# A change to a kernel

A Trainium2 kernel in raw Bass. Each change is traced through the code before it is run; then its result is given, and at the end why.

## The inputs

From the reference program:

~~~python
kernel_name = 'mk_seq_preln_d1_jaxref_r8_48a0a1'
_drawn_inputs = setup_inputs
def setup_inputs(seed: int=0):
    np.random.seed(seed)
    _w = jnp.asarray
    def _L0_attn_setup():
        import jax, jax.numpy as jnp
        import numpy as np
        D = 128
        H = 16
        HD = D // H
        B = 2
        T = 256
        def _apply_rotary(x, rope):
            x1, x2 = (x[..., ::2], x[..., 1::2])
            sin, cos = (rope[..., ::2], rope[..., 1::2])
            return jnp.concatenate([x1 * cos - x2 * sin, x1 * sin + x2 * cos], axis=-1)
        key = jax.random.key(seed)
        k0, k1, k2 = jax.random.split(key, 3)
        s = 1.0 / np.sqrt(D)
        return {'x': jax.random.normal(k0, (B, T, D), dtype=jnp.float32), 'qkv_w': jax.random.normal(k1, (D, 3 * D), dtype=jnp.float32) * s, 'qkv_b': jnp.zeros((3 * D,), dtype=jnp.float32), 'out_w': jax.random.normal(k2, (D, D), dtype=jnp.float32) * s, 'out_b': jnp.zeros((D,), dtype=jnp.float32)}
    _L0_attn_in = _L0_attn_setup()
    def _L0_ffn_setup():
        import jax, jax.numpy as jnp
        import numpy as np
        B, N, D = (4, 256, 128)
        SPARSITY = 0.01
        key = jax.random.key(seed)
        k1, k2, k3 = jax.random.split(key, 3)
        x = jax.random.normal(k1, (B, N, D), dtype=jnp.float32)
        spatial = jax.random.normal(k2, (D, D), dtype=jnp.float32) * 0.02
        freq = jnp.fft.fft(spatial, axis=-1)
        k = int(D * SPARSITY)
        mag = jnp.abs(freq)
        kth = jax.lax.top_k(mag, k)[0][:, -1:]
        w_sparse = jnp.where(mag >= kth, freq, 0.0 + 0j)
        bias = jax.random.normal(k3, (D,), dtype=jnp.float32) * 0.01
        return {'x': x, 'w_freq_real': jnp.real(w_sparse).astype(jnp.float32), 'w_freq_imag': jnp.imag(w_sparse).astype(jnp.float32), 'bias': bias}
    _L0_ffn_in = _L0_ffn_setup()
    _d = {'L0_attn_x': _L0_attn_in['x'], 'L0_attn_qkv_w': _L0_attn_in['qkv_w'], 'L0_attn_qkv_b': _L0_attn_in['qkv_b'], 'L0_attn_out_w': _L0_attn_in['out_w'], 'L0_attn_out_b': _L0_attn_in['out_b'], 'L0_ffn_w_freq_real': _L0_ffn_in['w_freq_real'], 'L0_ffn_w_freq_imag': _L0_ffn_in['w_freq_imag'], 'L0_ffn_bias': _L0_ffn_in['bias']}
    _x0 = _d['L0_attn_x']
    _d['L0_attn_x'] = jax.random.normal(jax.random.fold_in(jax.random.key(seed), 1), (4, 1024, 128), dtype=_x0.dtype)
    del _x0
    return _d
def setup_inputs(seed=0):
    import zlib
    import numpy as np
    out = dict(_drawn_inputs(seed))
    spreads = {'L0_attn_qkv_b': (0.0, 0.1), 'L0_attn_out_b': (0.0, 0.1)}
    factors = {'L0_ffn_bias': 6.33}
    for name, (base, spread) in spreads.items():
        noise = np.random.default_rng([zlib.crc32(name.encode()), seed]).standard_normal(out[name].shape)
        drawn = base * np.exp(spread * noise) if base else spread * noise
        out[name] = jnp.asarray(drawn.astype(out[name].dtype))
    for name, factor in factors.items():
        out[name] = (out[name] * factor).astype(out[name].dtype)
    return out
~~~

## The kernel

This version passes the check below. Parts that the changes do not touch are left out, as marked.

~~~python
from contextlib import ExitStack
import concourse.bass as bass
from concourse import mybir
F32 = mybir.dt.float32
BF16 = mybir.dt.bfloat16
ACT = mybir.ActivationFunctionType
ALU = mybir.AluOpType
AX_X = mybir.AxisListType.X
P = 128
B, T, D = 4, 1024, 128
H, HD = 16, 8
HPG = 4
HG = H // HPG
G = B * HG
TILES = T // P
HALF = 512
HT = HALF // P
PARTS = 3
PR = PARTS * HD
KROWS = PARTS * PR
MROW = 96
SROWS = MROW + PARTS
VC = HD + 1
EPS = 1e-5
SCALE = float(HD) ** -0.5
NEG = -1e38
STEPS = []
for half in range(2):
# ... lines 29 to 31 left out
NS = len(STEPS)
UNITS = []
for s, (_, _, _, w, _) in enumerate(STEPS):
    UNITS += [(s, 0, 4)] if 2 * w <= HALF else [(s, 0, 2), (s, 2, 2)]
NU = len(UNITS)
UNITS_OF = [[n for n, u in enumerate(UNITS) if u[0] == s] for s in range(NS)]
DIAG = [n for n, u in enumerate(UNITS) if STEPS[u[0]][4]]
ND = len(DIAG)
LEAD = 2
RING = 8
HALF_END = [HT - 1, NS - 1]
assert NU % 2 == 0 and 2 * NU % RING == 0
MUNITS = []
# ... lines 45 to 55 left out
NM = len(MUNITS)
M_END = [sum(1 for m in MUNITS if m[0] == 0), NM]
assert NM % 2 == 0
_cost = [m[3] * m[5] + P // 2 for m in MUNITS]
M_AT = [0]
# ... lines 61 to 66 left out
def _ring_order(last):
    order = []
    for s in range(NS):
        if not last:
            order += [("max", m) for m in range(M_AT[s], M_AT[s + 1])]
        order += [("turned maxima", 1)] * (s == 0) + [("turned outputs", 0)] * (s == A_T0)
        if not last:
            order += [("turned maxima", 0)] * (s == M_T0)
        order += [("turned outputs", 1)] * (s == NS - 1)
    return {use: n for n, use in enumerate(order)}
NRING = 3
AT_RING = _ring_order(False)
AT_RING_LAST = _ring_order(True)
RING_USES = len(AT_RING)
RING_FIRST = NM + 1
assert RING_USES % NRING == 0 and RING_FIRST % NRING == 0
FIRST_POS = {m: m if m < M_END[0] else m + 1 for m in range(NM)}
def build(nc, x, w_qkv, b_qk, b_v, w_out, b_out, w_re, w_im, b_ffn,
          rope_c, rope_s, dft_c, dft_s, dft_ns, ident_in, identb_in, mask_in, pad_in, q_scr, k_scr, out):
    with ExitStack() as ctx:
        def sb(name, shape, dt=F32):
            return ctx.enter_context(nc.sbuf_tensor(name, shape, dt))
        def sem(name):
            return ctx.enter_context(nc.semaphore(name))
# ... lines 91 to 93 left out
        bvw = sb("bvw", [P, D])
        wo = sb("wo", [P, D])
        bo = sb("bo", [P, D])
        bf = sb("bf", [P, D])
        wr = sb("wr", [P, D])
        wi = sb("wi", [P, D])
        tc = sb("tc", [P, T])
        ts = sb("ts", [P, T])
        dc = sb("dc", [P, D])
        dsn = sb("dsn", [P, D])
        dns = sb("dns", [P, D])
        ident = sb("ident", [P, P])
        identb = sb("identb", [P, P], BF16)
        mask = sb("mask", [P, P], BF16)
        a12 = sb("a12", [P, 2, D])
        mffn = sb("mffn", [P, D])
        xs = sb("xs", [P, B * TILES, D])
# ... lines 111 to 117 left out
        parts = sb("parts", [P, 2, 2, PARTS, HALF], BF16)
# ... lines 119 to 128 left out
        rden = sb("rden", [P, 2, HT, HPG])
        st3 = sb("st3", [P, TILES, 6])
        mv3 = sb("mv3", [P, TILES, 2])
        mean3 = sb("mean3", [P, B * TILES])
        rs3 = sb("rs3", [P, B * TILES])
        prod = [[pr[:, 2 * half + qk] for qk in range(2)] for half in range(2)]
        rest = [[pr[:, 4 + half, qk, :] for qk in range(2)] for half in range(2)]
        at, aT, yn, ynT = ([pr[:, 2 * n + half, 0, :] for half in range(2)] for n in range(4))
        res = [pr[:, half, 1, :] for half in range(2)]
        ps = ctx.enter_context(nc.psum_tensor("ps", [P, 8, HALF], F32))
        S_BANK = [0, 2]
        PV_BANK = 6
        RING_BANK = [4, 5, 7]
        x_in = sem("x_in")
        consts_in = sem("consts_in")
        zeroed = sem("zeroed")
        ffn_a = sem("ffn_a")
        ffn_a_out = sem("ffn_a_out")
        ffn_m = sem("ffn_m")
# ... lines 148 to 159 left out
        rest_done = sem("rest_done")
        part2_done = sem("part2_done")
# ... lines 162 to 170 left out
        exp_done = sem("exp_done")
# ... lines 172 to 180 left out
        var3_done = sem("var3_done")
        std3_done = sem("std3_done")
        yn_done = sem("yn_done")
        y_turned = sem("y_turned")
        ynT_done = sem("ynT_done")
# ... lines 186 to 189 left out
        part1_done = sem("part1_done")
        v_read = sem("v_read")
        bias_done = sem("bias_done")
        bias_row = sem("bias_row")
        bias_ready = sem("bias_ready")
# ... lines 195 to 198 left out
        EARLY, LATE = 6, 12
# ... lines 200 to 203 left out
        def _(sp):
# ... lines 205 to 223 left out
            def load_q(g, u, half):
                for rep in range(PARTS):
                    dst = qb[rep * PR:(rep + 1) * PR, u, half].rearrange("r e t -> r (e t)")
                    src = q_rows[g, half] if isinstance(g, int) else \
                        q_rows[bass.ds(g, 1), half].rearrange("o r t -> (o r) t")
                    sp.dma_start(dst, src).then_inc(q_in[u][half], 16)
            def load_k(g, u, half):
                rows = k_rows[g, half] if isinstance(g, int) else \
                    k_rows[bass.ds(g, 1), half].rearrange("o r t -> (o r) t")
                for rep in range(PARTS):
                    cut = PR - rep * HD
                    base = rep * PR
                    whole = kb[:, u, half].rearrange("r e t -> r (e t)")
                    sp.dma_start(whole[base:base + cut], rows[rep * HD:PR]).then_inc(k_in[u][half], 16)
                    if rep:
                        sp.dma_start(whole[base + cut:base + PR], rows[0:rep * HD]).then_inc(k_in[u][half], 16)
            def store_parts(b):
                for half in range(2):
                    for qk, scr in ((0, q_scr), (1, k_scr)):
                        sp.wait_ge(part2_done, 4 * b + 2 * half + qk + 1)
                        for part in range(PARTS):
                            dst = scr[bass.ds(b, 1), :, half, part].rearrange("o g r t -> (o g) r t")
                            src = parts[:, half, qk, part, :]
                            sp.dma_start(dst, src).then_inc(parts_out[half], 16)
            store_parts(0)
            for half in range(2):
                sp.wait_ge(parts_out[half], 16 * 2 * PARTS + 16)
            for u in range(2):
                for half in range(2):
                    load_q(u, u, half)
                    load_k(u, u, half)
            with sp.Fori(1, B) as b:
                store_parts(b)
            for half in range(2):
                sp.wait_ge(parts_out[half], 16 * 2 * PARTS * B + 16)
            def max_rows_to(count, u, half):
                sp.wait_ge(ring_read, count)
                dst = qb[MROW:MROW + PARTS, u, half].rearrange("r e (a q) -> r (e a) q", q=P)
                sp.dma_start(dst, mT[:, half, :]).then_inc(m_in[half], 16)
            max_rows_to(M_END[0] + 1, 0, 0)
            def sp_group(i, u, last):
                g = i * 2 + u
                pos = AT_RING_LAST if last and u == 1 else AT_RING
# ... lines 267 to 285 left out
            with sp.Fori(0, B) as b:
                for half in range(2):
                    sp.wait_ge(res_done, 2 * b + half + 1)
                    dst = o_v[:, bass.ds(b, 1), half * HT:(half + 1) * HT, :].rearrange("p o t d -> p (o t) d")
                    sp.dma_start(dst, res[half].rearrange("p (t d) -> p t d", d=D)).then_inc(stored[half], 16)
            for half in range(2):
                sp.wait_ge(stored[half], 16 * B + 16)
        @block.gpsimd
        def _(pool):
            pool.memset(vres[:].rearrange("p g (n c) -> p g n c", c=VC)[:, :, :, HD:VC], 1.0)
            pool.memset(vpad[:, :, :, :, VC:].rearrange("p u t e c -> p (u t e) c"), 0.0)
            pool.memset(mcut[:].bitcast(F32), 0.0).then_inc(zeroed, 1)
            with pool.Fori(0, B) as b:
                for half in range(2):
                    k = 2 * b + half
                    for qk in range(2):
                        pool.wait_ge(proj_read, 4 * k + 2 * qk + 2)
                        pool.tensor_tensor(prod[half][qk][:, 0], prod[half][qk][:, 0], prod[half][qk][:, 1],
                                           ALU.add).then_inc(rot_done, 1)
                    for qk in range(2):
                        pool.wait_ge(part0_done, 2 * k + qk + 1)
                        pool.tensor_tensor(rest[half][qk], prod[half][qk][:, 0], parts[:, half, qk, 0, :],
                                           ALU.subtract).then_inc(rest_done, 1)
            chain = [0]
            def done(ins):
                chain[0] += 1
                ins.then_inc(pool_step, 1)
                return chain[0]
            def cut_max(before, half, max_count):
                at0 = chain[0]
                def own(ins):
                    n = done(ins) - at0
                    pool.wait_ge(pool_step, before + n)
                pool.wait_ge((ring_read, max_joined)[half], max_count)
                m = negm[:, half, :]
                if half == 0:
                    src = mpart[:, 0, 0].rearrange("p e q -> p (e q)")
                else:
                    src = m
                n = HPG * HT
                pool.sem_inc(pool_gate)
                cut = [mcut[:, half, a * n:(a + 1) * n] for a in range(PARTS)]
                own(pool.tensor_copy(cut[0], src))
                own(pool.tensor_tensor(mrest[:, half, :], src, cut[0], ALU.subtract))
                pool.sem_inc(pool_gate)
                own(pool.tensor_copy(cut[1], mrest[:, half, :]))
                pool.tensor_tensor(cut[2], mrest[:, half, :], cut[1], ALU.subtract).then_inc(mcut_done, 1)
            def copy_v(g, u):
                pool.sem_inc(pool_gate)
                src = vres[:, g, :] if isinstance(g, int) else vres[:, bass.ds(g, 1), :].rearrange("p o f -> p (o f)")
                pool.tensor_copy(vpad[:, u, :, :, 0:VC].rearrange("p t e c -> p (t e) c"),
                                 src.rearrange("p (n c) -> p n c", c=VC)).then_inc(v_ready, 1)
            def diagonal(i, u, s):
                for n in UNITS_OF[s]:
                    _, _, heads = UNITS[n]
                    w = STEPS[s][3]
                    pool.wait_ge(exp_done, i * (2 * NU) + NU * u + n + 1)
                    pool.sem_inc(pool_gate)
                    at_slot = pr[:, (NU * u + n) % RING]
                    if heads == 2:
                        view, pat = at_slot[:, :, 0:P], [[0, 2], [1, P]]
                    else:
                        view = at_slot[:, :, 0:2 * w].rearrange("p a (c q) -> p a c q", c=2)[:, :, :, 0:P]
                        pat = [[0, 2], [0, 2], [1, P]]
                    pool.affine_select(out=view, in_=view, compare_op=ALU.is_ge, fill=0.0, base=0,
                                       pattern=pat, channel_multiplier=-1).then_inc(diag_done, 1)
            pool.wait_ge(v_read, 2 * B)
            pool.wait_ge(bias_ready, 1)
            copy_v(0, 0)
            cut_max(0, 0, M_END[0])
            for s in range(LEAD):
                diagonal(0, 0, s)
            def add_out_bias(g):
                n = B * TILES // G
                rows = xs[:, bass.ds(g * n, n), :]
                pool.tensor_tensor(rows, rows, bo[:].rearrange("p (o d) -> p o d", o=1).to_broadcast([P, n, D]), ALU.add)
            def pool_group(i, u, last):
                end = last and u == 1
                g = i * 2 + u
# ... lines 365 to 367 left out
                if not end:
                    cut_max(i * (2 * 6) + 6 + 6 * u, 0, i * (2 * RING_USES) + RING_USES * u + RING_FIRST
                            + AT_RING["max", M_END[0] - 1] + 1)
                    pool.wait_ge(pv_done, i * (2 * NS) + NS * u + NS)
                    copy_v(g + 1, 1 - u)
                add_out_bias(g)
# ... lines 374 to 391 left out
        def _(pe):
# ... lines 393 to 397 left out
            def turn_tokens(b):
                for half in range(2):
                    pe.wait_ge(xn_done, 2 * b + half + 1)
                    for t in range(HT):
                        mm = pe.transpose(ps[:, 6 + half, t * P:(t + 1) * P], xn[:, half, t, :], ident[:])
                    mm.then_inc(xnT_turned, 1)
            def project(b, half):
                k = 2 * b + half
                pe.wait_ge(xnT_done, k + 1)
                if not (isinstance(k, int) and k == 0):
                    pe.wait_ge(proj_read, 4 * k)
                for j in range(4):
                    pe.matmul(ps[:, 1 + j, :], wq[:, j, :], xnT[:, half, :],
                              start=True, stop=True).then_inc(proj_done, 1)
                if not (isinstance(k, int) and k == 0):
                    pe.wait_ge(v_read, k)
                for t in range(HT):
                    mm = pe.matmul(ps[:, 5, t * P:(t + 1) * P], xnT[:, half, t * P:(t + 1) * P], wq[:, 4, :],
                                   start=(t == 0), stop=True, skip_group_check=True)
                mm.then_inc(proj_done, 1)
            turn_tokens(0)
            project(0, 0)
# ... lines 420 to 423 left out
            project(B - 1, 1)
            pe.wait_ge(late_in, 16 * LATE)
            pe.wait_ge(proj_read, 4 * 2 * B)
            pe.matmul(ps[:, 0, 0:D], wr[:], dc[:], start=True, stop=False)
            pe.matmul(ps[:, 0, 0:D], wi[:], dsn[:], start=False, stop=True)
            pe.matmul(ps[:, 1, 0:D], wi[:], dc[:], start=True, stop=False)
            pe.matmul(ps[:, 1, 0:D], wr[:], dns[:], start=False, stop=True).then_inc(ffn_a, 1)
            pe.wait_ge(ffn_a_out, 1)
            pe.matmul(ps[:, 2, 0:D], a12[:, 0, :], dc[:], start=True, stop=False)
            pe.matmul(ps[:, 2, 0:D], a12[:, 1, :], dns[:], start=False, stop=True).then_inc(ffn_m, 1)
            pe.wait_ge(bias_done, 1)
            pe.matmul(ps[:, 3, 0:D], bvw[:], wo[:], start=True, stop=True).then_inc(bias_row, 1)
            def ring_bank(base, pos):
                if not (isinstance(base, int) and base + pos < NRING):
                    pe.wait_ge(ring_read, base + (pos - NRING + 1))
                return RING_BANK[pos % NRING]
            def max_scores(u, m, base, pos):
                half, qt, h0, heads, k0, w, diag, _ = MUNITS[m]
                bank = ring_bank(base, pos)
                for n in range(heads):
                    mm = pe.matmul(ps[:, bank, n * w:(n + 1) * w],
                                   qb[0:MROW, u, half, h0 + n, qt * P:(qt + 1) * P],
                                   kb[0:MROW, u, k0 // HALF, h0 + n, 0:w],
                                   start=(n == 0), stop=not diag, skip_group_check=True)
                if diag:
                    for n in range(heads):
                        mm = pe.matmul(ps[:, bank, (n + 1) * w - P:(n + 1) * w], identb[:], mask[:],
                                       start=False, stop=True, skip_group_check=True)
                mm.then_inc(ring_filled, 1)
            def wait_operands(i, u, half):
                pe.wait_ge(q_in[u][half], i * 48 + 48)
                pe.wait_ge(k_in[u][half], i * 80 + 80)
            def turn_max(base, pos, cuts, half):
                pe.wait_ge(mcut_done, cuts)
                bank = ring_bank(base, pos)
                pe.transpose(ps[:, bank, :].bitcast(BF16)[:, 0:P], mcut[:, half, :], identb[:]).then_inc(ring_filled, 1)
# ... lines 460 to 493 left out
            def turn_out(i, u, half, base, pos):
                pe.wait_ge(oraw_done, i * 4 + 2 * u + half + 3)
                bank = ring_bank(base, pos)
                for t in range(HT):
                    mm = pe.transpose(ps[:, bank, t * P:(t + 1) * P], oraw[:, half, t * P:(t + 1) * P], ident[:])
                mm.then_inc(ring_filled, 1)
            pe.wait_ge(zeroed, 1)
            for half in range(2):
                wait_operands(0, 0, half)
                for m in range(M_END[half - 1] if half else 0, M_END[half]):
                    max_scores(0, m, 0, FIRST_POS[m])
                if half == 0:
                    turn_max(0, M_END[0], 1, 0)
            pe.wait_ge(ffn_m_out, 1)
            pe.wait_ge(bias_ready, 1)
            pe.wait_ge(m_in[0], 16)
            for s in range(LEAD):
                for n in UNITS_OF[s]:
                    scores(0, 0, n)
            def pe_group(i, u, last):
                end = last and u == 1
                nxt = (i, 1) if u == 0 else (i + 1, 0)
                pos = AT_RING_LAST if end else AT_RING
                base = i * (2 * RING_USES) + RING_USES * u + RING_FIRST
                for s in range(NS):
                    a = s + LEAD
                    if a < NS:
                        if a == HT:
                            pe.wait_ge(m_in[1], i * 32 + 16 * u + 32)
                        units = [(i, u, n) for n in UNITS_OF[a]]
                    elif not end:
                        if a == NS:
                            pe.wait_ge(m_in[0], i * 32 + 16 * u + 32)
                        units = [(*nxt, n) for n in UNITS_OF[a - NS]]
                    else:
                        units = []
                    maxima = [] if end else list(range(M_AT[s], M_AT[s + 1]))
                    def some_maxima(count):
                        for m in maxima[:count]:
                            if m == 0:
                                wait_operands(*nxt, 0)
                            if m == M_END[0]:
                                wait_operands(*nxt, 1)
                            max_scores(1 - u, m, base, pos["max", m])
                        del maxima[:count]
                    if s in HALF_END:
                        value_step(i, u, s)
                    for n in units:
                        some_maxima(1)
                        scores(*n)
                    if s not in HALF_END:
                        some_maxima(1)
                        value_step(i, u, s)
                    some_maxima(NM)
                    if s == 0:
                        turn_max(base, pos["turned maxima", 1], i * 4 + 2 * u + 2, 1)
                    if s == A_T0:
                        turn_out(i, u, 0, base, pos["turned outputs", 0])
                    if s == M_T0 and not end:
                        turn_max(base, pos["turned maxima", 0], i * 4 + 2 * u + 3, 0)
                    if s == NS - 1:
                        turn_out(i, u, 1, base, pos["turned outputs", 1])
            with pe.Fori(0, G // 2 - 1) as i:
                for u in range(2):
                    pe_group(i, u, False)
            for u in range(2):
                pe_group(G // 2 - 1, u, True)
            pe.wait_ge(exp_done, NU * G)
            with pe.Fori(0, B) as b:
                for half in range(2):
                    pe.wait_ge(at_done, 2 * b + half + 1)
                    for t in range(HT):
                        mm = pe.transpose(ps[:, half, t * P:(t + 1) * P], at[half][:, t * P:(t + 1) * P], ident[:])
                    mm.then_inc(a_turned, 1)
                for half in range(2):
                    pe.wait_ge(aT_done, 2 * b + half + 1)
                    pe.wait_ge(out_proj_read, 2 * b + half + 1)
                    for t in range(HT):
                        mm = pe.matmul(ps[:, 2 + half, t * P:(t + 1) * P], aT[half][:, t * P:(t + 1) * P], wo[:],
                                       start=(t == 0), stop=True, skip_group_check=True)
                    mm.then_inc(out_proj_done, 1)
            with pe.Fori(0, B) as b:
                for half in range(2):
                    pe.wait_ge(yn_done, 2 * b + half + 1)
                    for t in range(HT):
                        mm = pe.transpose(ps[:, half, t * P:(t + 1) * P], yn[half][:, t * P:(t + 1) * P], ident[:])
                    mm.then_inc(y_turned, 1)
                for half in range(2):
                    pe.wait_ge(ynT_done, 2 * b + half + 1)
                    pe.wait_ge(ffn_read, 2 * b + half + 1)
                    for t in range(HT):
                        mm = pe.matmul(ps[:, 4 + half, t * P:(t + 1) * P], ynT[half][:, t * P:(t + 1) * P], mffn[:],
                                       start=(t == 0), stop=True, skip_group_check=True)
                    mm.then_inc(ffn_done, 1)
        @block.scalar
        def _(act):
            def root(b):
                act.wait_ge(var_done, b + 1)
                act.activation(rstd[:], rstd[:], ACT.Sqrt).then_inc(std_done, 1)
            def tokens_out(b):
                for half in range(2):
                    act.wait_ge(xnT_turned, 2 * b + half + 1)
                    act.copy(xnT[:, half, :], ps[:, 6 + half, :]).then_inc(xnT_done, 1)
            def values_out(b, half):
                act.wait_ge(proj_done, 5 * (2 * b + half) + 5)
                act.sem_inc(act_gate)
                for t in range(HT):
                    dst = vres[:, bass.ds(b * HG, HG), :].rearrange("p g (t e c) -> p g t e c", e=HPG, c=VC)[
                        :, :, half * HT + t, :, 0:HD]
                    ins = act.copy(dst, ps[:, 5, t * P:(t + 1) * P].rearrange("p (g e c) -> p g e c", e=HPG, c=HD))
                ins.then_inc(v_read, 1)
# ... lines 605 to 667 left out
            act.wait_ge(ring_read, RING_FIRST + RING_USES * (G - 1) + len(AT_RING_LAST))
            def outputs_in(b):
                for half in range(2):
                    if not (isinstance(b, int) and b == 0):
                        act.wait_ge(a_turned, 2 * b + half - 1)
                        act.sem_inc(act_gate)
                    src = attn[:, bass.ds(b * HG, HG), half * HT:(half + 1) * HT, :] if not isinstance(b, int) else \
                        attn[:, b * HG:(b + 1) * HG, half * HT:(half + 1) * HT, :]
                    act.copy(at[half].rearrange("p (t g c) -> p g t c", g=HG, t=HT), src).then_inc(at_done, 1)
            def turned_out(b):
                for half in range(2):
                    act.wait_ge(a_turned, 2 * b + half + 1)
                    act.copy(aT[half], ps[:, half, :]).then_inc(aT_done, 1)
            outputs_in(0)
            with act.Fori(0, B - 1) as b:
                turned_out(b)
                outputs_in(b + 1)
            turned_out(B - 1)
            act.wait_ge(var3_done, B)
            act.activation(rs3[:], rs3[:], ACT.Sqrt).then_inc(std3_done, 1)
            with act.Fori(0, B) as b:
                for half in range(2):
                    act.wait_ge(y_turned, 2 * b + half + 1)
                    act.copy(ynT[half], ps[:, half, :]).then_inc(ynT_done, 1)
        @block.vector
        def _(dve):
            def own(ins, count):
                ins.then_inc(dve_step, 1)
                dve.wait_ge(dve_step, count)
            def stats(b):
                dve.wait_ge(x_in, 16 * b + 16)
                dve.sem_inc(dve_gate)
                for t in range(TILES):
                    ins = dve.bn_stats(st[:, t, :], xs[:, bass.ds(b * TILES + t, 1), :].rearrange("p o d -> p (o d)"))
                own(ins, 3 * b + 1)
                dve.sem_inc(dve_gate)
                for t in range(TILES):
                    ins = dve.bn_aggr(mv[:, t, :], st[:, t, :])
                own(ins, 3 * b + 2)
                dve.tensor_scalar(rstd[:], mv[:, :, 1], EPS, None, ALU.add).then_inc(var_done, 1)
            def norm(b):
                dve.wait_ge(std_done, b + 1)
                own(dve.reciprocal(rstd[:], rstd[:]), 3 * b + 3)
                for half in range(2):
                    for t in range(HT):
                        j = half * HT + t
                        ins = dve.tensor_scalar(xn[:, half, t, :],
                                                xs[:, bass.ds(b * TILES + j, 1), :].rearrange("p o d -> p (o d)"),
                                                mv[:, j, 0:1], rstd[:, j:j + 1], ALU.subtract, ALU.mult)
                    ins.then_inc(xn_done, 1)
            def rotate(b, half):
                k = 2 * b + half
                for j in range(4):
                    dve.wait_ge(proj_done, 5 * k + j + 1)
                    dve.scalar_tensor_tensor(out=prod[half][j // 2][:, j % 2], in0=ps[:, 1 + j, :],
                                             scalar=bq[:, j:j + 1],
                                             in1=(tc, ts)[j % 2][:, half * HALF:(half + 1) * HALF],
                                             op0=ALU.add, op1=ALU.mult).then_inc(proj_read, 1)
            def batch(b, last):
                rotate(b, 0)
                if not last:
                    stats(b + 1)
                rotate(b, 1)
                if not last:
                    norm(b + 1)
                for half in range(2):
                    for qk in range(2):
                        dve.wait_ge(part1_done, 4 * b + 2 * half + qk + 1)
                        dve.tensor_tensor(parts[:, half, qk, 2, :], rest[half][qk], parts[:, half, qk, 1, :],
                                          ALU.subtract).then_inc(part2_done, 1)
            stats(0)
            norm(0)
            dve.wait_ge(consts_in, 16 * EARLY)
            with dve.Fori(0, B - 1) as b:
                batch(b, False)
            batch(B - 1, True)
            n1 = 3 * B
            def take_max(m, base, pos):
                half, qt, h0, heads, _, w, _, which = MUNITS[m]
                dve.wait_ge(ring_filled, base + (pos + 1))
                dve.tensor_reduce(mpart[:, half, which, h0:h0 + heads, qt],
                                  ps[:, RING_BANK[pos % NRING], 0:heads * w].rearrange("p (e k) -> p e k", e=heads),
                                  AX_X, ALU.max, negate=True).then_inc(ring_read, 1)
                if m == NM - 1:
                    dve.wait_ge(ring_read, base + (pos + 1))
                    dve.tensor_tensor(negm[:, 1, :], mpart[:, 1, 0].rearrange("p e q -> p (e q)"),
                                      mpart[:, 1, 1].rearrange("p e q -> p (e q)"), ALU.min).then_inc(max_joined, 1)
            def max_row_out(base, pos, half, rows):
                dve.wait_ge(ring_filled, base + (pos + 1))
                if rows is not None:
                    dve.wait_ge(m_in[half], rows)
                n = PARTS * HPG * HT
                dve.tensor_copy(mT[:, half, :],
                                ps[0:n, RING_BANK[pos % NRING], :].bitcast(BF16)[:, 0:P]).then_inc(ring_read, 1)
            def outputs(i, u, half, base, pos, own_count):
                dve.wait_ge(ring_filled, base + (pos + 1))
                o = ps[:, RING_BANK[pos % NRING], :].rearrange("p (t e c) -> p t e c", t=HT, c=32)
                own(dve.reciprocal(rden[:, half], o[:, :, :, HD]), own_count)
                g = i * 2 + u
                dst = attn[:, bass.ds(g, 1), half * HT:(half + 1) * HT, :] if not isinstance(g, int) else \
                    attn[:, g:g + 1, half * HT:(half + 1) * HT, :]
                dst = dst.rearrange("p o t (e c) -> p (o t) e c", c=HD)
                dve.tensor_tensor(dst, o[:, :, :, 0:HD],
                                  rden[:, half].rearrange("p t (e o) -> p t e o", o=1).to_broadcast([P, HT, HPG, HD]),
                                  ALU.mult).then_inc(ring_read, 1)
            dve.wait_ge(bias_row, 1)
            dve.tensor_tensor(bo[:], bo[:], ps[:, 3, 0:D], ALU.add).then_inc(bias_ready, 1)
            for m in range(NM):
                if m == M_END[0]:
                    max_row_out(0, M_END[0], 0, None)
                take_max(m, 0, FIRST_POS[m])
            def dve_group(i, u, last):
                end = last and u == 1
                pos = AT_RING_LAST if end else AT_RING
                base = i * (2 * RING_USES) + RING_USES * u + RING_FIRST
                for s in range(NS):
                    if not end:
                        for m in range(M_AT[s], M_AT[s + 1]):
                            take_max(m, base, pos["max", m])
                    if s == 0:
                        max_row_out(base, pos["turned maxima", 1], 1, i * 32 + 16 * u + 16)
                    if s == A_T0:
                        outputs(i, u, 0, base, pos["turned outputs", 0], i * 4 + n1 + 2 * u + 1)
                    if s == M_T0 and not end:
                        max_row_out(base, pos["turned maxima", 0], 0, i * 32 + 16 * u + 16)
                    if s == NS - 1:
                        outputs(i, u, 1, base, pos["turned outputs", 1], i * 4 + n1 + 2 * u + 2)
# ... lines 795 to 797 left out
            for u in range(2):
                dve_group(G // 2 - 1, u, True)
            n2 = n1 + 2 * G
            with dve.Fori(0, B) as b:
                for half in range(2):
                    dve.wait_ge(out_proj_done, 2 * b + half + 1)
                    rows = xs[:, bass.ds(b * TILES + half * HT, HT), :]
                    dve.tensor_tensor(rows, rows, ps[:, 2 + half, :].rearrange("p (t d) -> p t d", d=D),
                                      ALU.add).then_inc(out_proj_read, 1)
                    dve.wait_ge(out_proj_read, 2 * b + half + 3)
                    dve.sem_inc(dve_gate)
                    for t in range(HT):
                        j = half * HT + t
                        ins = dve.bn_stats(st3[:, j, :],
                                           xs[:, bass.ds(b * TILES + j, 1), :].rearrange("p o d -> p (o d)"))
                own(ins, 2 * b + (n2 + 1))
                dve.sem_inc(dve_gate)
                for t in range(TILES):
                    ins = dve.bn_aggr(mv3[:, t, :], st3[:, t, :])
                own(ins, 2 * b + (n2 + 2))
                dve.tensor_scalar(rs3[:, bass.ds(b * TILES, TILES)], mv3[:, :, 1], EPS, None, ALU.add)
                dve.tensor_copy(mean3[:, bass.ds(b * TILES, TILES)], mv3[:, :, 0]).then_inc(var3_done, 1)
            dve.wait_ge(std3_done, 1)
            own(dve.reciprocal(rs3[:], rs3[:]), n2 + 2 * B + 1)
            def norm3(b):
                for half in range(2):
                    if not (isinstance(b, int) and b == 0):
                        dve.wait_ge(y_turned, 2 * b + half - 1)
                    for t in range(HT):
                        j = b * TILES + half * HT + t
                        ins = dve.tensor_scalar(yn[half][:, t * P:(t + 1) * P],
                                                xs[:, bass.ds(j, 1), :].rearrange("p o d -> p (o d)"),
                                                mean3[:, bass.ds(j, 1)], rs3[:, bass.ds(j, 1)],
                                                ALU.subtract, ALU.mult)
                    ins.then_inc(yn_done, 1)
            def finish(b):
                for half in range(2):
                    dve.wait_ge(stored[half], 16 * b + 16)
                    dve.wait_ge(ffn_done, 2 * b + half + 1)
                    dve.tensor_tensor(res[half].rearrange("p (t d) -> p t d", d=D),
                                      xs[:, bass.ds(b * TILES + half * HT, HT), :],
                                      ps[:, 4 + half, :].rearrange("p (t d) -> p t d", d=D),
                                      ALU.add).then_inc(ffn_read, 1)
            norm3(0)
            with dve.Fori(0, B - 1) as b:
                norm3(b + 1)
                finish(b)
            finish(B - 1)
def kernel(**inputs):
    import numpy as np
    import concourse.bacc as bacc
    from concourse.bass_utils import run_bass_kernel_spmd as run
    x = np.ascontiguousarray(inputs["L0_attn_x"])
    w = np.asarray(inputs["L0_attn_qkv_w"])
    bias = np.asarray(inputs["L0_attn_qkv_b"])
    g, d, e = np.meshgrid(np.arange(HG), np.arange(HD), np.arange(HPG), indexing="ij")
    even = 2 * (d % (HD // 2)) + d // (HD // 2)
    odd = 2 * (d % (HD // 2)) + 1 - d // (HD // 2)
    head = (g * HPG + e) * HD
    straight, swapped = (head + even).reshape(-1), (head + odd).reshape(-1)
    cols = [straight, swapped, D + straight, D + swapped]
    w_qkv = np.ascontiguousarray(np.stack([w[:, c] for c in cols] + [w[:, 2 * D:]], axis=1))
    b_qk = np.ascontiguousarray(np.stack([bias[c] for c in cols], axis=1))
    f = (np.float32(1.0) / np.float32(10000.0) ** (np.arange(0, HD, 2, dtype=np.float32) / np.float32(HD))).astype(np.float32)
    angle = (np.arange(T, dtype=np.float32)[:, None] * f[None, :]).astype(np.float64)
    rope = np.concatenate([np.sin(angle), np.cos(angle)], axis=-1)
    sin, cos = rope[:, 0::2], rope[:, 1::2]
    dim = d.reshape(-1)
    rope_c = np.ascontiguousarray(cos[:, dim % 4].T.astype(np.float32))
    rope_s = np.ascontiguousarray((sin[:, dim % 4] * np.where(dim < 4, -1.0, 1.0)).T.astype(np.float32))
    k = np.arange(D)
    turn = 2 * np.pi * (k[:, None] * k[None, :] % D) / D
    dft_c, dft_s = np.cos(turn).astype(np.float32), np.sin(turn).astype(np.float32)
    eye = np.eye(P, dtype=np.float32)
    bf = mybir.dt.np(BF16)
    future = np.where(np.arange(P)[None, :] > np.arange(P)[:, None], NEG, 0.0).astype(bf)
    pad = np.zeros((SROWS - KROWS, 2 * 2 * HPG * HALF), bf)
    pad[MROW - KROWS:] = 1
    nc = bacc.Bacc("TRN2", target_bir_lowering=False, num_devices=1)
    arrays, args = {}, []
    for name, a in (("x", x), ("w_qkv", w_qkv), ("b_qk", b_qk), ("b_v", bias[2 * D:, None]),
                    ("w_out", inputs["L0_attn_out_w"]), ("b_out", np.asarray(inputs["L0_attn_out_b"])[None, :]),
                    ("w_re", inputs["L0_ffn_w_freq_real"]), ("w_im", inputs["L0_ffn_w_freq_imag"]),
                    ("b_ffn", np.asarray(inputs["L0_ffn_bias"])[None, :]),
                    ("rope_c", rope_c), ("rope_s", rope_s), ("dft_c", dft_c), ("dft_s", dft_s), ("dft_ns", -dft_s),
                    ("ident", eye), ("identb", eye.astype(bf)), ("mask", future), ("pad", pad)):
        a = np.ascontiguousarray(a)
        arrays[f"in_{name}"] = a
        args.append(nc.dram_tensor(f"in_{name}", a.shape, mybir.dt.from_np(a.dtype), kind="ExternalInput").ap())
    for name in ("q_scr", "k_scr"):
        args.append(nc.dram_tensor(name, (B, HG, 2, PARTS, HD * HPG, HALF), BF16, kind="Internal").ap())
    args.append(nc.dram_tensor("out_0", (B, T, D), F32, kind="ExternalOutput").ap())
    build(nc, *args)
    r = run(nc, [arrays], core_ids=[0])
    return r.results[0]["out_0"]
~~~

## The check

Each version is built for the chip and then run in the instruction-level simulator with its race detector on. The run must end, and the outputs must be finite and agree with the reference within bounds. A version can fail by a data race, a semaphore race, a deadlock, NaN or inf, wrong values, a read of memory that it has not written, or a refusal by the build. The simulator fills memory that was never written with NaN and refuses most reads of bytes that still belong to an earlier tile. The race detector takes semaphore waits and drains, with what follows from them, as order. Queue order serves between TensorE's matmuls and transposes, except in the row-tile case below; on another engine it does not order a compute instruction's write after an earlier compute instruction's read, whatever the distance. It also counts as data races, when nothing orders them, two engines on one PSUM bank and 32-partition quadrant, reads included; two matmuls from different row tiles of one tiling mode into one bank and quadrant; and two Pool instructions in which different Q7 cores both read or both write the same 16 partitions, the cores being counted from each operand's start partition. A wait on an engine's compute instruction covers its earlier compute instructions. Most reads of SBUF or PSUM bytes last written under another tensor's name are refused, padding included.

## Change 1, to the kernel above

~~~diff
--- before.py
+++ after.py
@@ -129,8 +129,7 @@
         rden = sb("rden", [P, 2, HT, HPG])
         st3 = sb("st3", [P, TILES, 6])
         mv3 = sb("mv3", [P, TILES, 2])
-        mean3 = sb("mean3", [P, B * TILES])
-        rs3 = sb("rs3", [P, B * TILES])
+        rs3 = sb("rs3", [P, TILES])
         prod = [[pr[:, 2 * half + qk] for qk in range(2)] for half in range(2)]
         rest = [[pr[:, 4 + half, qk, :] for qk in range(2)] for half in range(2)]
         at, aT, yn, ynT = ([pr[:, 2 * n + half, 0, :] for half in range(2)] for n in range(4))
@@ -252,7 +251,8 @@
                 for half in range(2):
                     load_q(u, u, half)
                     load_k(u, u, half)
-            with sp.Fori(1, B) as b:
+                store_parts(1 + u)
+            with sp.Fori(3, B) as b:
                 store_parts(b)
             for half in range(2):
                 sp.wait_ge(parts_out[half], 16 * 2 * PARTS * B + 16)
@@ -350,11 +350,11 @@
                     pool.affine_select(out=view, in_=view, compare_op=ALU.is_ge, fill=0.0, base=0,
                                        pattern=pat, channel_multiplier=-1).then_inc(diag_done, 1)
             pool.wait_ge(v_read, 2 * B)
-            pool.wait_ge(bias_ready, 1)
             copy_v(0, 0)
             cut_max(0, 0, M_END[0])
             for s in range(LEAD):
                 diagonal(0, 0, s)
+            pool.wait_ge(bias_ready, 1)
             def add_out_bias(g):
                 n = B * TILES // G
                 rows = xs[:, bass.ds(g * n, n), :]
@@ -424,15 +424,7 @@
             project(B - 1, 1)
             pe.wait_ge(late_in, 16 * LATE)
             pe.wait_ge(proj_read, 4 * 2 * B)
-            pe.matmul(ps[:, 0, 0:D], wr[:], dc[:], start=True, stop=False)
-            pe.matmul(ps[:, 0, 0:D], wi[:], dsn[:], start=False, stop=True)
-            pe.matmul(ps[:, 1, 0:D], wi[:], dc[:], start=True, stop=False)
-            pe.matmul(ps[:, 1, 0:D], wr[:], dns[:], start=False, stop=True).then_inc(ffn_a, 1)
-            pe.wait_ge(ffn_a_out, 1)
-            pe.matmul(ps[:, 2, 0:D], a12[:, 0, :], dc[:], start=True, stop=False)
-            pe.matmul(ps[:, 2, 0:D], a12[:, 1, :], dns[:], start=False, stop=True).then_inc(ffn_m, 1)
-            pe.wait_ge(bias_done, 1)
-            pe.matmul(ps[:, 3, 0:D], bvw[:], wo[:], start=True, stop=True).then_inc(bias_row, 1)
+            pe.wait_ge(v_read, 2 * B)
             def ring_bank(base, pos):
                 if not (isinstance(base, int) and base + pos < NRING):
                     pe.wait_ge(ring_read, base + (pos - NRING + 1))
@@ -504,6 +496,15 @@
                     max_scores(0, m, 0, FIRST_POS[m])
                 if half == 0:
                     turn_max(0, M_END[0], 1, 0)
+                    pe.matmul(ps[:, 0, 0:D], wr[:], dc[:], start=True, stop=False)
+                    pe.matmul(ps[:, 0, 0:D], wi[:], dsn[:], start=False, stop=True)
+                    pe.matmul(ps[:, 1, 0:D], wi[:], dc[:], start=True, stop=False)
+                    pe.matmul(ps[:, 1, 0:D], wr[:], dns[:], start=False, stop=True).then_inc(ffn_a, 1)
+                    pe.wait_ge(bias_done, 1)
+                    pe.matmul(ps[:, 3, 0:D], bvw[:], wo[:], start=True, stop=True).then_inc(bias_row, 1)
+            pe.wait_ge(ffn_a_out, 1)
+            pe.matmul(ps[:, 2, 0:D], a12[:, 0, :], dc[:], start=True, stop=False)
+            pe.matmul(ps[:, 2, 0:D], a12[:, 1, :], dns[:], start=False, stop=True).then_inc(ffn_m, 1)
             pe.wait_ge(ffn_m_out, 1)
             pe.wait_ge(bias_ready, 1)
             pe.wait_ge(m_in[0], 16)
@@ -558,8 +559,7 @@
                     pe_group(i, u, False)
             for u in range(2):
                 pe_group(G // 2 - 1, u, True)
-            pe.wait_ge(exp_done, NU * G)
-            with pe.Fori(0, B) as b:
+            def project_out(b):
                 for half in range(2):
                     pe.wait_ge(at_done, 2 * b + half + 1)
                     for t in range(HT):
@@ -572,19 +572,25 @@
                         mm = pe.matmul(ps[:, 2 + half, t * P:(t + 1) * P], aT[half][:, t * P:(t + 1) * P], wo[:],
                                        start=(t == 0), stop=True, skip_group_check=True)
                     mm.then_inc(out_proj_done, 1)
-            with pe.Fori(0, B) as b:
+            def spectral(b):
                 for half in range(2):
                     pe.wait_ge(yn_done, 2 * b + half + 1)
                     for t in range(HT):
-                        mm = pe.transpose(ps[:, half, t * P:(t + 1) * P], yn[half][:, t * P:(t + 1) * P], ident[:])
+                        mm = pe.transpose(ps[:, 4 + half, t * P:(t + 1) * P], yn[half][:, t * P:(t + 1) * P], ident[:])
                     mm.then_inc(y_turned, 1)
                 for half in range(2):
                     pe.wait_ge(ynT_done, 2 * b + half + 1)
                     pe.wait_ge(ffn_read, 2 * b + half + 1)
                     for t in range(HT):
-                        mm = pe.matmul(ps[:, 4 + half, t * P:(t + 1) * P], ynT[half][:, t * P:(t + 1) * P], mffn[:],
+                        mm = pe.matmul(ps[:, 6 + half, t * P:(t + 1) * P], ynT[half][:, t * P:(t + 1) * P], mffn[:],
                                        start=(t == 0), stop=True, skip_group_check=True)
                     mm.then_inc(ffn_done, 1)
+            pe.wait_ge(exp_done, NU * G)
+            project_out(0)
+            with pe.Fori(0, B - 1) as b:
+                project_out(b + 1)
+                spectral(b)
+            spectral(B - 1)
         @block.scalar
         def _(act):
             def root(b):
@@ -678,17 +684,22 @@
                 for half in range(2):
                     act.wait_ge(a_turned, 2 * b + half + 1)
                     act.copy(aT[half], ps[:, half, :]).then_inc(aT_done, 1)
+            def normed_out(b):
+                for half in range(2):
+                    act.wait_ge(y_turned, 2 * b + half + 1)
+                    act.copy(ynT[half], ps[:, 4 + half, :]).then_inc(ynT_done, 1)
+            def root3(b):
+                act.wait_ge(var3_done, b + 1)
+                act.activation(rs3[:], rs3[:], ACT.Sqrt).then_inc(std3_done, 1)
             outputs_in(0)
+            turned_out(0)
+            root3(0)
             with act.Fori(0, B - 1) as b:
-                turned_out(b)
                 outputs_in(b + 1)
-            turned_out(B - 1)
-            act.wait_ge(var3_done, B)
-            act.activation(rs3[:], rs3[:], ACT.Sqrt).then_inc(std3_done, 1)
-            with act.Fori(0, B) as b:
-                for half in range(2):
-                    act.wait_ge(y_turned, 2 * b + half + 1)
-                    act.copy(ynT[half], ps[:, half, :]).then_inc(ynT_done, 1)
+                turned_out(b + 1)
+                normed_out(b)
+                root3(b + 1)
+            normed_out(B - 1)
         @block.vector
         def _(dve):
             def own(ins, count):
@@ -723,6 +734,15 @@
                                              scalar=bq[:, j:j + 1],
                                              in1=(tc, ts)[j % 2][:, half * HALF:(half + 1) * HALF],
                                              op0=ALU.add, op1=ALU.mult).then_inc(proj_read, 1)
+            def third_parts(b):
+                for half in range(2):
+                    for qk in range(2):
+                        dve.wait_ge(part1_done, 4 * b + 2 * half + qk + 1)
+                        dve.tensor_tensor(parts[:, half, qk, 2, :], rest[half][qk], parts[:, half, qk, 1, :],
+                                          ALU.subtract).then_inc(part2_done, 1)
+            stats(0)
+            norm(0)
+            dve.wait_ge(consts_in, 16 * EARLY)
             def batch(b, last):
                 rotate(b, 0)
                 if not last:
@@ -730,14 +750,7 @@
                 rotate(b, 1)
                 if not last:
                     norm(b + 1)
-                for half in range(2):
-                    for qk in range(2):
-                        dve.wait_ge(part1_done, 4 * b + 2 * half + qk + 1)
-                        dve.tensor_tensor(parts[:, half, qk, 2, :], rest[half][qk], parts[:, half, qk, 1, :],
-                                          ALU.subtract).then_inc(part2_done, 1)
-            stats(0)
-            norm(0)
-            dve.wait_ge(consts_in, 16 * EARLY)
+                third_parts(b)
             with dve.Fori(0, B - 1) as b:
                 batch(b, False)
             batch(B - 1, True)
@@ -770,12 +783,12 @@
                 dve.tensor_tensor(dst, o[:, :, :, 0:HD],
                                   rden[:, half].rearrange("p t (e o) -> p t e o", o=1).to_broadcast([P, HT, HPG, HD]),
                                   ALU.mult).then_inc(ring_read, 1)
-            dve.wait_ge(bias_row, 1)
-            dve.tensor_tensor(bo[:], bo[:], ps[:, 3, 0:D], ALU.add).then_inc(bias_ready, 1)
             for m in range(NM):
                 if m == M_END[0]:
                     max_row_out(0, M_END[0], 0, None)
                 take_max(m, 0, FIRST_POS[m])
+            dve.wait_ge(bias_row, 1)
+            dve.tensor_tensor(bo[:], bo[:], ps[:, 3, 0:D], ALU.add).then_inc(bias_ready, 1)
             def dve_group(i, u, last):
                 end = last and u == 1
                 pos = AT_RING_LAST if end else AT_RING
@@ -798,37 +811,36 @@
             for u in range(2):
                 dve_group(G // 2 - 1, u, True)
             n2 = n1 + 2 * G
-            with dve.Fori(0, B) as b:
+            def residual(b):
                 for half in range(2):
                     dve.wait_ge(out_proj_done, 2 * b + half + 1)
                     rows = xs[:, bass.ds(b * TILES + half * HT, HT), :]
                     dve.tensor_tensor(rows, rows, ps[:, 2 + half, :].rearrange("p (t d) -> p t d", d=D),
                                       ALU.add).then_inc(out_proj_read, 1)
+                for half in range(2):
                     dve.wait_ge(out_proj_read, 2 * b + half + 3)
                     dve.sem_inc(dve_gate)
                     for t in range(HT):
                         j = half * HT + t
                         ins = dve.bn_stats(st3[:, j, :],
                                            xs[:, bass.ds(b * TILES + j, 1), :].rearrange("p o d -> p (o d)"))
-                own(ins, 2 * b + (n2 + 1))
+                own(ins, 3 * b + (n2 + 1))
                 dve.sem_inc(dve_gate)
                 for t in range(TILES):
                     ins = dve.bn_aggr(mv3[:, t, :], st3[:, t, :])
-                own(ins, 2 * b + (n2 + 2))
-                dve.tensor_scalar(rs3[:, bass.ds(b * TILES, TILES)], mv3[:, :, 1], EPS, None, ALU.add)
-                dve.tensor_copy(mean3[:, bass.ds(b * TILES, TILES)], mv3[:, :, 0]).then_inc(var3_done, 1)
-            dve.wait_ge(std3_done, 1)
-            own(dve.reciprocal(rs3[:], rs3[:]), n2 + 2 * B + 1)
+                own(ins, 3 * b + (n2 + 2))
+                dve.tensor_scalar(rs3[:], mv3[:, :, 1], EPS, None, ALU.add).then_inc(var3_done, 1)
             def norm3(b):
+                dve.wait_ge(std3_done, b + 1)
+                own(dve.reciprocal(rs3[:], rs3[:]), 3 * b + (n2 + 3))
                 for half in range(2):
                     if not (isinstance(b, int) and b == 0):
                         dve.wait_ge(y_turned, 2 * b + half - 1)
                     for t in range(HT):
-                        j = b * TILES + half * HT + t
+                        j = half * HT + t
                         ins = dve.tensor_scalar(yn[half][:, t * P:(t + 1) * P],
-                                                xs[:, bass.ds(j, 1), :].rearrange("p o d -> p (o d)"),
-                                                mean3[:, bass.ds(j, 1)], rs3[:, bass.ds(j, 1)],
-                                                ALU.subtract, ALU.mult)
+                                                xs[:, bass.ds(b * TILES + j, 1), :].rearrange("p o d -> p (o d)"),
+                                                mv3[:, j, 0:1], rs3[:, j:j + 1], ALU.subtract, ALU.mult)
                     ins.then_inc(yn_done, 1)
             def finish(b):
                 for half in range(2):
@@ -836,12 +848,14 @@
                     dve.wait_ge(ffn_done, 2 * b + half + 1)
                     dve.tensor_tensor(res[half].rearrange("p (t d) -> p t d", d=D),
                                       xs[:, bass.ds(b * TILES + half * HT, HT), :],
-                                      ps[:, 4 + half, :].rearrange("p (t d) -> p t d", d=D),
+                                      ps[:, 6 + half, :].rearrange("p (t d) -> p t d", d=D),
                                       ALU.add).then_inc(ffn_read, 1)
+            residual(0)
             norm3(0)
             with dve.Fori(0, B - 1) as b:
+                residual(b + 1)
+                finish(b)
                 norm3(b + 1)
-                finish(b)
             finish(B - 1)
 def kernel(**inputs):
     import numpy as np
~~~

### Trace

**Step 1. Hunks in order.**
- Tensors: `mean3` is dropped and `rs3` shrinks to [P, TILES].
- SP: `store_parts(1 + u)` moves between loads, and the Fori starts at 3.
- Pool: `bias_ready` wait moves behind `diagonal`.
- PE prologue: matmuls into banks 0, 1, 2, 3 move into and behind the first maxima; a `v_read` wait is added.
- PE tail: `project_out` and `spectral` are interleaved. Spectral uses banks 4, 5 for transposes and 6, 7 for products.
- ACT tail: `normed_out` and `root3` per batch (`std3_done`, `var3_done`, `ynT_done`).
- DVE: `third_parts` is factored out, the `bo` addition moves behind `take_max`, and `residual`, `norm3`, `finish` are interleaved with new `dve_step` counts.

**Step 2. SP.** Are all batches stored once? Calls are 0, 1 (u=0), 2 (u=1), then Fori(3, 4) gives 3: four batches, final `parts_out` 96*4+16, as waited. `load_q(1, 1, half)` reads group 1 of batch 0, covered by the wait for 96+16 ahead of the loop. Stores of batches 1 and 2 go to other DRAM rows. `store_parts(1)` waits `part2_done` 5 to 8. DVE raises it in `batch`, from projections that PE issues before any q or k wait. The u=1 loads are first needed in `pe_group`, so no cycle arises.

**Step 3. Ring banks in the prologue.** The ring now starts before the FFN matmuls. Bank 5 was read by ACT in `values_out`; `pe.wait_ge(v_read, 2 * B)` closes it. Bank 4 (j=3) was read by DVE; `proj_read` 32 closes it. Bank 7 was read by `tokens_out`; `project(B-1, 1)` waits `xnT_done` 8. `ring_bank` skips waits only for positions 0 to 2, which touch 4, 5, 7 once each.

**Step 4. Moved FFN matmuls.** Banks 1, 2, 3 had DVE readers, all covered by `proj_read` 32. Bank 0 has no printed earlier reader. The pair into bank 0 begins with start=True, as does that into bank 1, and maxima between use other banks. Scores reuse banks 0 to 3: before them PE waits `ffn_m_out` and `bias_ready`, the latter after DVE's read of bank 3. Bank 0 and 1 readers are covered by `ffn_a_out`. `late_in` is still waited first.

**Step 5. Prologue liveness.** PE half 0 fills ring positions; DVE now starts `take_max` without `bias_row`. After M_END[0] reads, Pool's `cut_max(0, 0, M_END[0])` runs, no longer behind `bias_ready`, and raises `mcut_done` to 1. PE turns it, then issues `ffn_a`, waits `bias_done`, and issues the row. Had Pool kept its old wait, PE would wait on `mcut_done`, Pool on `bias_ready`, DVE on `bias_row`; moving it cuts that loop. PE then does half 1, DVE takes those maxima and adds `bo`. Pool's `diagonal` waits `exp_done`, which needs scores behind `bias_ready`; nothing there needs Pool's later wait.

DVE's and Pool's prologues show no increment of `ffn_a_out`, `ffn_m_out` or `bias_done`; the presumable producer is ACT, whose deciding lines are left out. PE now waits `bias_done` before `ffn_m`, and `ffn_a` now needs all of DVE's `third_parts`. ACT's place for these steps cannot be read, so this stays a residual uncertainty.

**Step 6. Pool without the early wait.** `copy_v` reads `vres` behind `v_read` 8. `cut_max` reads `mpart` behind `ring_read`, a DVE increment later than everything DVE did before. `add_out_bias` reads `bo`, and its `bias_ready` wait precedes the first `pool_group`. The ordering closes.

**Step 7. Tail liveness.** b=0: ACT writes `at`, PE turns it (`a_turned` 2), ACT writes `aT`, PE raises `out_proj_done` to 2. DVE `residual(0)` raises `var3_done` to 1, ACT `root3(0)` gives `std3_done` 1, and `norm3(0)` gives `yn_done` 2.

First trip: ACT `outputs_in(1)` waits `a_turned` 1, 2. PE `project_out(1)` waits `out_proj_read` 3, 4; with the two initial credits implied by the unchanged formulas, `residual(0)` makes 4. PE then runs `spectral(0)` on `yn_done` 1, 2. ACT does `turned_out(1)` and `normed_out(0)`. DVE `residual(1)` gives `var3_done` 2, `finish(0)` gets `ffn_done` 1, 2, and `norm3(1)` gets `std3_done` 2 from `root3(1)`.

Middle trip b=1: PE `project_out(2)` needs `out_proj_read` 5, 6, from `residual(1)`; `spectral(1)` needs `yn_done` 3, 4, and `ffn_read` 3, 4 from `finish(0)`. Last trip b=2: `residual(3)`, `finish(2)`, `norm3(3)`; then `spectral(3)`, `normed_out(3)`, `finish(3)` close with `ffn_read` 7, 8 from `finish(2)`.

**Step 8. One `rs3` and `mv3` for all batches.** Can `residual(b+1)` overwrite them while `norm3(b)` still reads? Queue order alone would not serve. `dve.wait_ge(out_proj_read, 2 * b + half + 3)` waits on DVE's own add, issued after `norm3(b)`, and covers its earlier instructions. `own(ins, 3*b+(n2+1))` lies before the `mv3` writes and `own(ins, 3*b+(n2+2))` before the `rs3` write. `st3` is closed likewise. ACT's in-place root is ordered by `var3_done` and `std3_done`. Mean reads `mv3[:, j, 0:1]`, still batch b because `norm3(b)` precedes `residual(b+1)`.

**Step 9. `dve_step` counts.** residual(0): n2+1, n2+2; norm3(0): n2+3; residual(1): n2+4, n2+5; norm3(1): n2+6. `finish` uses none. They match the issue order.

**Step 10. Tail banks and slots.** Banks 0/1 are rewritten after `aT_done`, 2/3 after `out_proj_read`, 4/5 after the previous `ynT_done`, 6/7 after `ffn_read`. First use of 4, 5, 7 follows DVE's ring reads through `yn_done`. Bank 6's reader is left out in part; PE waited `oraw_done` for the last half in `turn_out`. `aT` is overwritten after `a_turned` of b+1, which PE issues behind the products of b; `ynT` likewise through `y_turned`. `yn[half]` waits `y_turned` 2b+half-1. `res[half]` waits `stored`. These regions of `pr` are disjoint.

**Step 11. Legality.** The scalars `mv3[:, j, 0:1]` and `rs3[:, j:j + 1]` are both fp32 [P, 1], legal under the Trainium skill's "VectorE: DVE Perf Modes". Each has its writer before its first read. SBUF shrinks.

**Step 12. Weighing.** No printed line yields a fault. The riskiest access is the reused `rs3`/`mv3`, closed by the self-waits on `out_proj_read` and `dve_step`. The remaining risk is a deadlock if unseen ACT lines place `bias_done` behind `ffn_m`, or `ffn_a` before the last parts. The forecast is a pass.

Verdict before the run: it passes the check (chance of passing: 82 in 100).

### Result

The version passed the check.

## Why change 1 passed

A near version deadlocked:

~~~text
DeadlockException: Deadlock detected!
simulate(): machine quiescent with 24 timeline(s) still parked — deadlock:
  core 0 I-190: parked on SemWait { wait: SyncWait { sync_type: semaphore, id: 133, ant_name: Some("ring_read"), wait_mode: sem_ge_imm, wait_value: Some(12), wait_reg: None }, receive_overhead_ns: 0 }
  core 0 I-2640: parked on SemWait { wait: SyncWait { sync_type: semaphore, id: 103, ant_name: Some("ffn_a"), wait_mode: sem_ge_imm, wait_value: Some(1), wait_reg: None }, receive_overhead_ns: 8 }
[cut]
~~~

From that version to this one (the hunks that bear on the fault; 4 others are left out):

~~~diff
--- before.py
+++ after.py
@@ -356,9 +351,9 @@
                                        pattern=pat, channel_multiplier=-1).then_inc(diag_done, 1)
             pool.wait_ge(v_read, 2 * B)
-            pool.wait_ge(bias_ready, 1)
             copy_v(0, 0)
             cut_max(0, 0, M_END[0])
             for s in range(LEAD):
                 diagonal(0, 0, s)
+            pool.wait_ge(bias_ready, 1)
             def add_out_bias(g):
                 n = B * TILES // G
~~~

The fragile place is the prologue. PE now issues `turn_max(0, M_END[0], 1, 0)` before the matmul that raises `bias_row`. `turn_max` waits `mcut_done` 1, raised only at the end of Pool's `cut_max(0, 0, M_END[0])`. This version puts `pool.wait_ge(bias_ready, 1)` after that call and the `diagonal` loop, still ahead of `add_out_bias`.

In the near version Pool waited `bias_ready` first. DVE raises it only after `dve.wait_ge(bias_row, 1)`, and PE's `bias_row` matmul lay behind `mcut_done`: PE, Pool and DVE closed a ring. DVE could not even reach `bias_row`, since `max_row_out(0, M_END[0], 0, None)` wants the turned maxima. The message fits. A wait for `ffn_a` 1 is parked because that matmul also follows `turn_max`. `ring_read` 12 is likely SP's `max_rows_to(M_END[0] + 1, 0, 0)`; the message names no engine, and the lines that fix `M_END` are left out. The deciding rule comes from the code: a wait must not precede, in its own stream, the increment on which its producer depends.

In the kernel before the change the same early Pool wait was harmless, because PE issued the `bias_row` matmul before any ring fill and DVE raised `bias_ready` before its first `take_max`.

On a chip. No chip run of this version is shown, and a pass in the simulator leaves that open.

The trace in hindsight. The forecast was right. Step 5 decided it: it named the loop over `mcut_done`, `bias_ready` and `bias_row`, and the moved Pool wait that cuts it. Recounted: `store_parts(1)` waits 5 to 8, `parts_out` ends at 96*4+16 = 400, `residual(0)` brings `out_proj_read` to 4 with two initial credits, and `finish(2)` brings `ffn_read` to 8. Step 5 left ACT's place for `ffn_a_out`, `ffn_m_out` and `bias_done` open because those lines are not printed; the clean run settles that no deadlock arises there. The two initial credits in step 7 and bank 6's earlier reader in step 10 also rested on lines left out, and the run reported no fault in either.

To carry over. When matmuls that feed a semaphore are moved behind another engine's result, walk that other engine's stream for an earlier wait on anything those matmuls lead to, such as `bias_ready` before `cut_max`.
